# A change to a kernel

A Trainium2 kernel in raw Bass. Each change is traced through the code before it is run; then its result is given, and at the end why.

## The inputs

The reference program's inputs, by name, type and shape:

~~~text
L0_attn_X: float32 [8, 256, 128]
L0_attn_ln1_w: float32 [2, 128]
L0_attn_ln1_b: float32 [2, 128]
L0_attn_ln2_w: float32 [2, 128]
L0_attn_ln2_b: float32 [2, 128]
L0_attn_WQ: float32 [2, 8, 128, 16]
L0_attn_WK: float32 [2, 8, 128, 16]
L0_attn_WV: float32 [2, 8, 128, 16]
L0_attn_gn_w: float32 [2, 128]
L0_attn_gn_b: float32 [2, 128]
L0_attn_WG: float32 [2, 128, 128]
L0_attn_WO: float32 [2, 128, 128]
L0_attn_ffn_w1: float32 [2, 128, 512]
L0_attn_ffn_b1: float32 [2, 512]
L0_attn_ffn_w2: float32 [2, 512, 128]
L0_attn_ffn_b2: float32 [2, 128]
L0_ffn_w_gate: int32 [384, 128]
L0_ffn_w_up: int32 [384, 128]
L0_ffn_w_down: int32 [128, 384]
~~~

## The kernel

This version passes the check below. Parts that the changes do not touch are left out, as marked.

~~~python
from contextlib import ExitStack
import numpy as np
import concourse.bass as bass
from concourse import mybir
F32 = mybir.dt.float32
I32 = mybir.dt.int32
ALU = mybir.AluOpType
ACT = mybir.ActivationFunctionType
AX_X = mybir.AxisListType.X
P = 128
B, S, D = 8, 256, 128
L, H = 2, 8
HD = D // H
FFN = 512
HID = 384
T = S // P
G = 4
NF = FFN // P
NS = HID // P
EPS = 1e-5
QSCALE = float(np.float32(1.0 / 127.0))
LAST_LAG = 3
N_ITER = B + LAST_LAG
LOOP_START = LAST_LAG + 1
LN1W, LN1B, LN2W, LN2B, GNB, B1 = 0, L, 2 * L, 3 * L, 4 * L, 5 * L
NVEC = 5 * L + L * NF
def constants():
    half = HD // 2
    pos = np.arange(S, dtype=np.float64)
    scale = ((np.arange(0, HD, 2) + 0.4 * HD) / (1.4 * HD))[None, :] ** (pos / 64)[:, None]
    ang = pos[:, None] * (1.0 / 10000.0 ** (np.arange(half, dtype=np.float64) / half))[None, :]
    gamma = 1.0 - np.exp(np.linspace(np.log(1.0 / 32), np.log(1.0 / 64), H))
    sign = np.tile([-1.0, 1.0], half)
# ... lines 34 to 50 left out
IDENT, CAUSAL, SAMEHEAD, HEADMEAN, EVENODD = 0, P, 2 * P, 3 * P, 3 * P + H
NMASK = 3 * P + H + 2
def retention_kernel(nc, x, ln1_w, ln1_b, ln2_w, ln2_b, WQ, WK, WV, gn_w, gn_b, WG, WO,
# ... lines 54 to 56 left out
    with ctx:
        def sb(name, shape, dt=F32):
            return ctx.enter_context(nc.sbuf_tensor(name, shape, dt))
        def sem(name):
            return ctx.enter_context(nc.semaphore(name))
        def sem2(name):
            return [sem(f"{name}{s}") for s in range(L)]
# ... lines 64 to 90 left out
        nrm = [sb(f"nrm{s}", [P, T, D]) for s in range(L)]
        xT = [sb(f"xT{s}", [P, S]) for s in range(L)]
# ... lines 93 to 118 left out
        SC = ctx.enter_context(nc.psum_tensor("SC", [P, G, 512], F32))
        A = [ctx.enter_context(nc.psum_tensor(f"A{s}", [P, 512], F32)) for s in range(L)]
        F = [ctx.enter_context(nc.psum_tensor(f"F{k}", [P, 512], F32)) for k in range(2)]
# ... lines 122 to 130 left out
        x_turned, xT_ready, qkv_done, g_done, rot_parts, qk_ready, v_ready, g_ready = (
            sem2(n) for n in ("x_turned", "xT_ready", "qkv_done", "g_done", "rot_parts", "qk_ready", "v_ready", "g_ready"))
        qk_turned, qkT_ready, state_done, scores_done, state_ready, y_done, yT_ready, ysq_ready = (
            sem2(n) for n in ("qk_turned", "qkT_ready", "state_done", "scores_done", "state_ready", "y_done", "yT_ready", "ysq_ready"))
        gvar_done, gvar_ready, grstd_ready, grstd_turned, grstdT_ready, grstd_spread, ys_ready, z_ready, o_done, yres_ready = (
            sem2(n) for n in ("gvar_done", "gvar_ready", "grstd_ready", "grstd_turned", "grstdT_ready", "grstd_spread",
                              "ys_ready", "z_ready", "o_done", "yres_ready"))
        scores_first, scores_second = sem2("scores_first"), sem2("scores_second")
        yb_ready, y_turned, y2T_ready, ffn2_done, x1_ready = (
            sem2(n) for n in ("yb_ready", "y_turned", "y2T_ready", "ffn2_done", "ffn_out"))
        ffn1_done = [[sem(f"ffn1_done{s}_{k}") for k in range(2)] for s in range(L)]
        h_ready = [[sem(f"h_ready{s}_{k}") for k in range(2)] for s in range(L)]
        xn_kept, s_turned, snT_ready, down_done, side_ready, ybx_ready, stored = (
            sem(n) for n in ("xn_kept", "s_turned", "snT_ready", "down_done", "side_ready", "ybx_ready", "stored"))
        gu_done = [sem(f"gu_done{k}") for k in range(NS)]
        sg_ready = [sem(f"sg_ready{k}") for k in range(NS)]
        sh_ready = [sem(f"sh_ready{k}") for k in range(NS)]
        def on(j):
            return not isinstance(j, int) or 0 <= j < B
        def wait(eng, s, value):
            if isinstance(value, int):
                if value > 0:
                    eng.wait_ge(s, value)
            else:
                eng.wait_ge(s, value)
        def passed(eng, s, j):
            wait(eng, s, j + 1)
        def bank_free(eng, *users):
            for s, j in users:
                if on(j):
                    passed(eng, s, j)
                    return
        def run(eng, iteration):
            for i in range(LOOP_START):
                iteration(i)
            with eng.Fori(LOOP_START, B - 1) as i:
                iteration(i)
            for i in range(B - 1, N_ITER):
                iteration(i)
        col = lambda k: vcol[:, k:k + 1]
        ident = msk[:, IDENT:IDENT + P]
        vp_flat = [vpad[s][:, :, :, :, :].rearrange("p t g a k -> p t g (a k)") for s in range(L)]
        def v_heads(s, t):
            v = vpad[s][:, t, :, :, :]
            return v[:, :, 0::3, :]
        SIDE_BANK = [1, 0, 0]
        FFN_BANK = [[1, 0], [0, 1]]
        MASK_ORDER = [[(2, 3), (0, 1)], [(0, 1), (2, 3)]]
        def tiles_of(buf, j):
            return buf[:, bass.ds(j * T, T), :]
        def tile_of(buf, j):
            return lambda t: buf[:, bass.ds(j * T + t, 1), :].rearrange("p a d -> p (a d)")
        block = ctx.enter_context(nc.Block())
        @block.sync
        def _(sp):
# ... lines 186 to 194 left out
            for k, W in enumerate((w_gate, w_up)):
                sp.dma_start(qint[k][:, :, :], W.rearrange("(n p) d -> p n d", p=P)).then_inc(ld_q, 16)
            sp.dma_start(qint[2][:, :, :], w_down.rearrange("p (n q) -> p n q", n=NS)).then_inc(ld_q, 16)
            for s in range(L):
                sp.dma_start(gw[s][:, :], gn_w[s:s + 1, :].partition_broadcast(T * H)).then_inc(ld_gw[s], 16)
            for k, W in enumerate((WQ, WK, WV)):
                sp.dma_start(wqkv[1][:, k, :, :], W[1].rearrange("h d k -> d h k")).then_inc(ld_qkv[1], 16)
            o_v = out.rearrange("b (t p) d -> p (b t) d", p=P)
            def iteration(i):
                j = i - 3
                if on(j):
                    passed(sp, x1_ready[1], j)
                    sp.dma_start(o_v[:, bass.ds(j * T, T), :], osb[:, :, :]).then_inc(stored, 16)
            run(sp, iteration)
            sp.wait_ge(stored, 16 * B)
        @block.scalar
        def _(act):
            act.dma_start(wg[0][:, :], WG[0]).then_inc(ld_wg[0], 16)
            act.dma_start(wo[0][:, :], WO[0]).then_inc(ld_wo[0], 16)
            act.dma_start(xall[:, T:, :], x.rearrange("b (t p) d -> p (b t) d", p=P)[:, T:, :]).then_inc(ld_x, 16)
            act.dma_start(spr[:, :, :], spread.rearrange("p (t d) -> p t d", t=T)).then_inc(ld_spr, 16)
            for s in range(L):
                act.dma_start(w1[s][:, :], ffn_w1[s]).then_inc(ld_w1[s], 16)
                act.dma_start(w2[s][:, :, :], ffn_w2[s].rearrange("(n p) d -> p n d", p=P)).then_inc(ld_w2[s], 16)
                act.dma_start(b2[s][:, :], ffn_b2[s:s + 1, :].partition_broadcast(P)).then_inc(ld_b2[s], 16)
            act.dma_start(wg[1][:, :], WG[1]).then_inc(ld_wg[1], 16)
            act.dma_start(wo[1][:, :], WO[1]).then_inc(ld_wo[1], 16)
            def x_affine(s, j):
                passed(act, x_turned[s], j)
                wait(act, g_done[s], j)
                nc.scalar.activation(xT[s][:, :], A[s][:, 0:S], ACT.Identity, bias=col(LN1B + s),
                                     scale=col(LN1W + s)).then_inc(xT_ready[s], 1)
            def keep_xn(j):
                passed(act, ln_done[0], j)
                nc.scalar.activation(tiles_of(lin[0], j), xn[:, :, :], ACT.Copy).then_inc(xn_kept, 1)
            def gate(s, j):
                passed(act, g_done[s], j)
                wait(act, z_ready[s], j)
                nc.scalar.activation(gT[s][:, :], A[s][:, 0:S], ACT.Silu).then_inc(g_ready[s], 1)
            def values(s, j):
                passed(act, rot_parts[s], j)
                wait(act, y_done[s], j)
                for t in range(T):
                    v = nc.scalar.activation(v_heads(s, t), SC[:, 2 * s + t, 2 * D:3 * D].rearrange(
                        "p (g a k) -> p g a k", g=G, a=2), ACT.Copy)
                v.then_inc(v_ready[s], 1)
            def qk_evacuate(s, j):
                passed(act, qk_turned[s], j)
                wait(act, y_done[s], j)
                nc.scalar.activation(qT[s][:, :], A[s][:, 0:S], ACT.Copy)
                for r in range(2):
                    k = nc.scalar.activation(kT[s][:, r, :], A[s][:, S:2 * S], ACT.Identity,
                                             scale=msk[:, EVENODD + r:EVENODD + r + 1])
                k.then_inc(qkT_ready[s], 1)
            def y_evacuate(s, j):
                passed(act, y_done[s], j)
                wait(act, ys_ready[s], j)
                nc.scalar.activation(yT[s][:, :], A[s][:, 0:S], ACT.Copy).then_inc(yT_ready[s], 1)
                wait(act, gvar_done[s], j)
                nc.scalar.activation(ysq[s][:, :], A[s][:, 0:S], ACT.Square).then_inc(ysq_ready[s], 1)
            def y_affine(s, j):
                passed(act, y_turned[s], j)
                wait(act, ffn1_done[s][1], j)
                nc.scalar.activation(y2T[s][:, :], F[s][:, 0:S], ACT.Identity, bias=col(LN2B + s),
                                     scale=col(LN2W + s)).then_inc(y2T_ready[s], 1)
            def ffn_silu(s, k, j):
                wait(act, ffn2_done[s], j)
                passed(act, ffn1_done[s][k], j)
                for r in range(2):
                    n = 2 * k + r
                    h = nc.scalar.activation(hT[s][:, n, :], F[FFN_BANK[s][k]][:, r * S:(r + 1) * S], ACT.Silu,
                                             bias=col(B1 + s * NF + n))
                h.then_inc(h_ready[s][k], 1)
            def side_input(j):
                passed(act, s_turned, j)
                wait(act, gu_done[NS - 1], j)
                nc.scalar.activation(snT[:, :], F[1][:, 0:S], ACT.Copy).then_inc(snT_ready, 1)
            def side_silu(k, j):
                passed(act, gu_done[k], j)
                wait(act, sh_ready[k], j)
                nc.scalar.activation(sg[:, k, :], F[SIDE_BANK[k]][:, 0:S], ACT.Silu).then_inc(sg_ready[k], 1)
            def iteration(i):
                j0, j1, j2, j3 = i, i - 1, i - 2, i - 3
                if on(j0):
                    x_affine(0, j0)
                    side_input(j0)
                    gate(0, j0)
                    keep_xn(j0)
                if on(j1):
                    y_affine(0, j1)
                if on(j0):
                    values(0, j0)
                if on(j3):
                    y_evacuate(1, j3)
                if on(j1):
                    ffn_silu(0, 0, j1)
                    ffn_silu(0, 1, j1)
                if on(j0):
                    side_silu(0, j0)
                    qk_evacuate(0, j0)
                    side_silu(1, j0)
                    side_silu(2, j0)
                if on(j2):
                    x_affine(1, j2)
                    gate(1, j2)
                if on(j3):
                    y_affine(1, j3)
                if on(j2):
                    values(1, j2)
                if on(j0):
                    y_evacuate(0, j0)
                if on(j3):
                    ffn_silu(1, 0, j3)
                    ffn_silu(1, 1, j3)
                if on(j2):
                    qk_evacuate(1, j2)
            act.wait_ge(vec_ready, 1)
            act.wait_ge(pad_ready, 1)
            run(act, iteration)
        @block.gpsimd
        def _(pool):
            nc.gpsimd.memset(half[:, :], -0.5)
            nc.gpsimd.memset(eps[:, :], EPS).then_inc(half_ready, 1)
            for s in range(L):
                last = nc.gpsimd.memset(vpad[s][:, :, :, :, :], 0.0)
            last.then_inc(pad_ready, 1)
            pool.wait_ge(half_ready, 1)
            def ln_root(k, j):
                passed(pool, ln_mv[k], j)
                nc.gpsimd.tensor_tensor(ve[k][:, :], mv[k][:, :, 1], eps[:, :], ALU.add).then_inc(ln_eps[k], 1)
                passed(pool, ln_eps[k], j)
                wait(pool, ln_done[k], j)
                nc.gpsimd.tensor_tensor(rs[k][:, :], ve[k][:, :], half[:, 0:T], ALU.pow).then_inc(ln_rstd[k], 1)
            def rotate_sum(s, j):
                passed(pool, rot_parts[s], j)
                wait(pool, state_done[s], j)
                nc.gpsimd.tensor_tensor(qk[s][:, :, :], rcos[s][:, :, :], rsin[s][:, :, :], ALU.add).then_inc(qk_ready[s], 1)
            def group_root(s, j):
                passed(pool, gvar_ready[s], j)
                wait(pool, grstd_turned[s], j)
                nc.gpsimd.tensor_tensor(grs[s][:, :], gve[s][:, :], half[:, :], ALU.pow).then_inc(grstd_ready[s], 1)
            def residual_plus_bias(s, j):
                passed(pool, yres_ready[s], j)
                wait(pool, x1_ready[s], j)
                nc.gpsimd.tensor_tensor(yb[s][:, :, :], yres[s][:, :, :],
                                        b2[s][:, :].unsqueeze(1).broadcast_to([P, T, D]), ALU.add).then_inc(yb_ready[s], 1)
                if s == L - 1:
                    passed(pool, yb_ready[s], j)
                    passed(pool, side_ready, j)
                    nc.gpsimd.tensor_tensor(ybx[:, :, :], yb[s][:, :, :], tiles_of(xall, j),
                                            ALU.add).then_inc(ybx_ready, 1)
            def iteration(i):
                j0, j1, j2, j3 = i, i - 1, i - 2, i - 3
                if on(j0):
                    rotate_sum(0, j0)
                if on(j1):
                    residual_plus_bias(0, j1)
                if on(j3):
                    group_root(1, j3)
                if on(j1):
                    ln_root(2, j1)
                if on(j3):
                    ln_root(4, j3)
                if on(j2):
                    rotate_sum(1, j2)
                if on(i + 1):
                    ln_root(0, i + 1)
                if on(j0):
                    group_root(0, j0)
                if on(i + 1):
                    ln_root(1, i + 1)
                if on(j3):
                    residual_plus_bias(1, j3)
                if on(j0):
                    ln_root(3, j0)
            pool.wait_ge(ld_b2[0], 16)
            pool.wait_ge(ld_b2[1], 16)
            ln_root(0, 0)
            ln_root(1, 0)
            run(pool, iteration)
        @block.vector
        def _(dve):
            def ln_statistics(k, src, j):
                wait(dve, ln_eps[k], j)
                if not isinstance(j, int):
                    passed(dve, ld_x, j)
                for t in range(T):
                    b = nc.vector.bn_stats(st[k][:, t, :], src(t))
                b.then_inc(ln_stats[k], 1)
                dve.wait_ge(ld_x, 32)
                passed(dve, ln_stats[k], j)
                for t in range(T):
                    b = nc.vector.bn_aggr(mv[k][:, t, :], st[k][:, t, :])
                b.then_inc(ln_mv[k], 1)
            def ln_normalise(k, dst, src, j):
                passed(dve, ln_rstd[k], j)
                for t in range(T):
                    b = nc.vector.tensor_scalar(dst[:, t, :], src(t), mv[k][:, t, 0:1], rs[k][:, t:t + 1],
                                                ALU.subtract, ALU.mult)
                b.then_inc(ln_done[k], 1)
            def tile(buf):
                return lambda t: buf[:, t, :]
            def input_stats(j):
                ln_statistics(0, tile_of(xall, j), j)
            def input_norm(j):
                if not (isinstance(j, int) and j == 0):
                    passed(dve, s_turned, j - 1)
                    passed(dve, xn_kept, j - 1)
                ln_normalise(0, xn, tile_of(xall, j), j)
            def ln1_stats(s, j):
                if s == 1:
                    dve.wait_ge(ld_x, 32)
                passed(dve, [ln_done[0], x1_ready[0]][s], j)
                ln_statistics(1 + s, tile(xn) if s == 0 else tile_of(lin[s], j), j)
            def ln1_norm(s, j):
                wait(dve, x_turned[s], j)
                ln_normalise(1 + s, nrm[s], tile(xn) if s == 0 else tile_of(lin[s], j), j)
            def rotate(s, j):
                passed(dve, qkv_done[s], j)
                wait(dve, qk_ready[s], j)
                q = SC[:, 2 * s:2 * s + 2, 0:2 * D]
                nc.vector.tensor_tensor(rcos[s][:, :, :], q, rot[:, 0, :, :], ALU.mult)
                for t in range(T):
                    pairs = SC[:, 2 * s + t, 0:2 * D].rearrange("p (n a) -> p n a", a=2)[:, :, ::-1]
                    r = nc.vector.tensor_tensor(rsin[s][:, t, :].rearrange("p (n a) -> p n a", a=2), pairs,
                                                rot[:, 1, t, :].rearrange("p (n a) -> p n a", a=2), ALU.mult)
                r.then_inc(rot_parts[s], 1)
            def mask_state(s, j):
                passed(dve, state_done[s], j)
                wait(dve, y_done[s], j)
                nc.vector.tensor_tensor(stm[s][:, :], A[s][:, 0:D], msk[:, SAMEHEAD:SAMEHEAD + P],
                                        ALU.mult).then_inc(state_ready[s], 1)
            def mask_scores(s, k, j):
                if k == 0:
                    passed(dve, scores_done[s], j)
                    wait(dve, y_done[s], j)
                causal = msk[:, CAUSAL:CAUSAL + P].unsqueeze(1).broadcast_to([P, 2 * T, P])
                for g in MASK_ORDER[s][k]:
                    m = nc.vector.tensor_tensor(sc[s][:, g, :, :], SC[:, g, :].rearrange("p (a n) -> p a n", n=P),
                                                causal, ALU.mult)
                m.then_inc([scores_first, scores_second][k][s], 1)
            def group_variance(s, j):
                passed(dve, gvar_done[s], j)
                wait(dve, grstd_ready[s], j)
                nc.vector.tensor_scalar(gve[s][:, :], A[s][:, 0:T * H], EPS, None, ALU.add).then_inc(gvar_ready[s], 1)
            def group_rstd(s, j):
                passed(dve, grstd_turned[s], j)
                wait(dve, grstd_spread[s], j)
                nc.vector.tensor_copy(grT[s][:, :], A[s][0:T * H, 0:P]).then_inc(grstdT_ready[s], 1)
            def gate_y(s, j):
                passed(dve, grstd_spread[s], j)
                passed(dve, yT_ready[s], j)
                nc.vector.tensor_tensor(ys[s][:, :], A[s][:, 0:S], yT[s][:, :], ALU.mult).then_inc(ys_ready[s], 1)
                passed(dve, ys_ready[s], j)
                passed(dve, g_ready[s], j)
                wait(dve, o_done[s], j)
                nc.vector.scalar_tensor_tensor(out=zT[s][:, :], in0=ys[s][:, :], scalar=col(GNB + s), in1=gT[s][:, :],
                                               op0=ALU.add, op1=ALU.mult).then_inc(z_ready[s], 1)
            def add_residual(s, j):
                passed(dve, o_done[s], j)
                if s == 0:
                    passed(dve, xn_kept, j)
                wait(dve, yb_ready[s], j)
                nc.vector.tensor_tensor(yres[s][:, :, :], A[s][:, 0:S].rearrange("p (t d) -> p t d", t=T),
                                        tiles_of(lin[s], j), ALU.add).then_inc(yres_ready[s], 1)
            def ln2_stats(s, j):
                passed(dve, yres_ready[s], j)
                ln_statistics(3 + s, tile(yres[s]), j)
            def ln2_norm(s, j):
                wait(dve, y_turned[s], j)
                ln_normalise(3 + s, nrm2[s], tile(yres[s]), j)
            def layer0_out(j):
                passed(dve, ffn2_done[0], j)
                passed(dve, yb_ready[0], j)
                nc.vector.tensor_tensor(tiles_of(lin[1], j), F[1][:, 0:S].rearrange("p (t d) -> p t d", t=T),
                                        yb[0][:, :, :], ALU.add).then_inc(x1_ready[0], 1)
            def layer1_out(j):
                passed(dve, ffn2_done[1], j)
                passed(dve, ybx_ready, j)
                if on(j - 1):
                    wait(dve, stored, 16 * j)
                nc.vector.tensor_tensor(osb[:, :, :], F[1][:, 0:S].rearrange("p (t d) -> p t d", t=T),
                                        ybx[:, :, :], ALU.add).then_inc(x1_ready[1], 1)
            def side_product(k, j):
                passed(dve, sg_ready[k], j)
                wait(dve, down_done, j)
                nc.vector.tensor_tensor(sh[:, k, :], F[SIDE_BANK[k]][:, S:2 * S], sg[:, k, :], ALU.mult).then_inc(sh_ready[k], 1)
            def side_out(j):
                passed(dve, down_done, j)
                nc.vector.tensor_tensor(tiles_of(xall, j), F[0][:, 0:S].rearrange("p (t d) -> p t d", t=T),
                                        tiles_of(xall, j), ALU.add).then_inc(side_ready, 1)
            def side_weights():
                dve.wait_ge(ld_q, 48)
                for k in range(3):
                    q = nc.vector.tensor_scalar(qflt[k][:, :, :], qint[k][:, :, :], QSCALE, None, ALU.mult)
                q.then_inc(qflt_ready, 1)
            def side_weights_out():
                dve.wait_ge(sw_turned, 1)
                for k in range(2):
                    nc.vector.tensor_copy(sw[k][:, :, :], SC[:, 2 + k, 0:NS * P].rearrange("p (n q) -> p n q", n=NS))
                nc.vector.tensor_copy(sw[2][:, :, :], F[0][:, 0:NS * P].rearrange("p (n q) -> p n q", n=NS)).then_inc(sw_ready, 1)
            def centre_values(s):
                dve.wait_ge(ld_qkv[s], 48)
                nc.vector.tensor_reduce(vmean[s][:, :], wqkv[s][:, 2, :, :], AX_X, ALU.add).then_inc(wv_sum[s], 1)
                dve.wait_ge(wv_sum[s], 1)
                nc.vector.tensor_scalar(vmean[s][:, :], vmean[s][:, :], -1.0 / HD, None, ALU.mult).then_inc(wv_mean[s], 1)
                dve.wait_ge(wv_mean[s], 1)
                nc.vector.tensor_tensor(wqkv[s][:, 2, :, :], wqkv[s][:, 2, :, :],
                                        vmean[s][:, :].unsqueeze(2).broadcast_to([P, H, HD]), ALU.add).then_inc(wv_ready[s], 1)
            def spread_weights(s):
                dve.wait_ge(ld_gw[s], 16)
                nc.vector.tensor_tensor(gspread[s][:, :, :], spr[:, :, :],
                                        gw[s][:, :].unsqueeze(1).broadcast_to([T * H, T, D]), ALU.mult).then_inc(gspread_ready[s], 1)
            def iteration(i):
                j0, j1, j2, j3 = i, i - 1, i - 2, i - 3
                if on(j1):
                    ln2_norm(0, j1)
                if on(j0):
                    rotate(0, j0)
                if isinstance(i, int) and i == 0:
                    side_weights_out()
                if on(i + 1):
                    input_stats(i + 1)
                if on(j3):
                    group_variance(1, j3)
                if on(j0):
                    side_product(0, j0)
                    side_product(1, j0)
                    mask_state(0, j0)
                if on(j3):
                    group_rstd(1, j3)
                if on(j1):
                    layer0_out(j1)
                    ln1_stats(1, j1)
                if on(j3):
                    gate_y(1, j3)
                if on(j0):
                    side_product(2, j0)
                    mask_scores(0, 0, j0)
                if on(j3):
                    add_residual(1, j3)
                    ln2_stats(1, j3)
                if on(j0):
                    mask_scores(0, 1, j0)
                if on(j1):
                    ln1_norm(1, j1)
                if on(j3):
                    ln2_norm(1, j3)
                if on(j2):
                    rotate(1, j2)
                if on(i + 1):
                    input_norm(i + 1)
                    ln1_stats(0, i + 1)
                if on(j0):
                    group_variance(0, j0)
                    side_out(j0)
                if on(j2):
                    mask_state(1, j2)
                if on(i + 1):
                    ln1_norm(0, i + 1)
                if on(j0):
                    group_rstd(0, j0)
                if on(j3):
                    layer1_out(j3)
                if on(j0):
                    gate_y(0, j0)
                if on(j2):
                    mask_scores(1, 0, j2)
                if on(j0):
                    add_residual(0, j0)
                    ln2_stats(0, j0)
                if on(j2):
                    mask_scores(1, 1, j2)
            dve.wait_ge(ld_x, 32)
            input_stats(0)
            dve.wait_ge(vec_turned, 1)
            nc.vector.tensor_copy(vcol[:, :], A[0][:, 0:NVEC]).then_inc(vec_ready, 1)
            input_norm(0)
            ln1_stats(0, 0)
            ln1_norm(0, 0)
            centre_values(0)
            dve.wait_ge(ld_spr, 16)
            spread_weights(0)
            side_weights()
            spread_weights(1)
            centre_values(1)
            dve.wait_ge(ld_rot, 16)
            run(dve, iteration)
        @block.tensor
        def _(pe):
            mm = nc.tensor.matmul
            def x_turn(s, j):
                passed(pe, ln_done[1 + s], j)
                bank_free(pe, (yres_ready[s], j - 1))
                for t in range(T):
                    m = nc.tensor.transpose(A[s][:, t * P:(t + 1) * P], nrm[s][:, t, :], ident)
                m.then_inc(x_turned[s], 1)
            def project(s, j):
                passed(pe, xT_ready[s], j)
                for t in range(T):
                    m = mm(SC[:, 2 * s + t, 0:3 * D], xT[s][:, t * P:(t + 1) * P],
                           wqkv[s][:, :, :, :].rearrange("p c h k -> p (c h k)"), start=True, stop=True)
                m.then_inc(qkv_done[s], 1)
                mm(A[s][:, 0:S], wg[s][:, :], xT[s][:, :], start=True, stop=True).then_inc(g_done[s], 1)
            def qk_turn(s, j):
                passed(pe, qk_ready[s], j)
                passed(pe, g_ready[s], j)
                for c in range(2):
                    for t in range(T):
                        m = nc.tensor.transpose(A[s][:, (c * T + t) * P:(c * T + t + 1) * P],
                                                qk[s][:, t, c * D:(c + 1) * D], ident)
                m.then_inc(qk_turned[s], 1)
            def state(s, j):
                passed(pe, qkT_ready[s], j)
                passed(pe, v_ready[s], j)
                mm(A[s][:, 0:D], qk[s][:, 0, D:2 * D], v_heads(s, 0), start=True, stop=True).then_inc(state_done[s], 1)
            def scores(s, r, t, j):
                for g in range(G):
                    rows = slice(32 * g, 32 * g + 32)
                    m = mm(SC[:, g, (r * T + t) * P:(r * T + t + 1) * P], kT[s][rows, r, t * P:(t + 1) * P],
                           qT[s][rows, t * P:(t + 1) * P], start=True, stop=True)
                if (r, t) == (1, T - 1):
                    m.then_inc(scores_done[s], 1)
            def attend(s, j):
                passed(pe, scores_first[s], j)
                passed(pe, scores_second[s], j)
                passed(pe, state_ready[s], j)
                for r in range(2):
                    for t in range(T):
                        for g in range(G):
                            head = vp_flat[s][:, t, g, 32 * r:32 * r + 32]
                            mm(A[s][32 * g:32 * g + 32, t * P:(t + 1) * P], head, sc[s][:, g, r * T + t, :],
                               start=(r == 0 and t == 0), stop=(r == 1 and t == 0), skip_group_check=True)
                mm(A[s][:, P:2 * P], stm[s][:, :], qT[s][:, P:2 * P], start=False, stop=True,
                   skip_group_check=True).then_inc(y_done[s], 1)
            def variance(s, j):
                passed(pe, ysq_ready[s], j)
                for t in range(T):
                    m = mm(A[s][:, t * H:(t + 1) * H], ysq[s][:, t * P:(t + 1) * P], msk[:, HEADMEAN:HEADMEAN + H],
                           start=True, stop=True)
                m.then_inc(gvar_done[s], 1)
            def rstd_turn(s, j):
                passed(pe, grstd_ready[s], j)
                nc.tensor.transpose(A[s][0:T * H, 0:P], grs[s][:, :], ident).then_inc(grstd_turned[s], 1)
            def rstd_spread(s, j):
                passed(pe, grstdT_ready[s], j)
                for t in range(T):
                    m = mm(A[s][:, t * P:(t + 1) * P], gspread[s][:, t, :], grT[s][:, :], start=True, stop=True)
                m.then_inc(grstd_spread[s], 1)
            def project_out(s, j):
                passed(pe, z_ready[s], j)
                for t in range(T):
                    m = mm(A[s][:, t * P:(t + 1) * P], zT[s][:, t * P:(t + 1) * P], wo[s][:, :], start=True, stop=True)
                m.then_inc(o_done[s], 1)
            def y_turn(s, j):
                passed(pe, ln_done[3 + s], j)
                for t in range(T):
                    m = nc.tensor.transpose(F[s][:, t * P:(t + 1) * P], nrm2[s][:, t, :], ident)
                m.then_inc(y_turned[s], 1)
            def ffn_in(s, k, j):
                for r in range(2):
                    n = 2 * k + r
                    m = mm(F[FFN_BANK[s][k]][:, r * S:(r + 1) * S], w1[s][:, n * P:(n + 1) * P], y2T[s][:, :], start=True, stop=True)
                m.then_inc(ffn1_done[s][k], 1)
            def ffn_out(s, t, j):
                passed(pe, h_ready[s][0], j)
                passed(pe, h_ready[s][1], j)
                for n in range(NF):
                    m = mm(F[1][:, t * P:(t + 1) * P], hT[s][:, n, t * P:(t + 1) * P], w2[s][:, n, :],
                           start=(n == 0), stop=(n == NF - 1))
                if t == T - 1:
                    m.then_inc(ffn2_done[s], 1)
            def side_turn(j):
                passed(pe, ln_done[0], j)
                for t in range(T):
                    m = nc.tensor.transpose(F[1][:, t * P:(t + 1) * P], xn[:, t, :], ident)
                m.then_inc(s_turned, 1)
            def side_in(k, j):
                passed(pe, snT_ready, j)
                b = F[SIDE_BANK[k]]
                mm(b[:, 0:S], sw[0][:, k, :], snT[:, :], start=True, stop=True)
                mm(b[:, S:2 * S], sw[1][:, k, :], snT[:, :], start=True, stop=True).then_inc(gu_done[k], 1)
            def side_down(j):
                for k in range(NS):
                    passed(pe, sh_ready[k], j)
                for t in range(T):
                    for k in range(NS):
                        m = mm(F[0][:, t * P:(t + 1) * P], sh[:, k, t * P:(t + 1) * P], sw[2][:, k, :],
                               start=(k == 0), stop=(k == NS - 1))
                m.then_inc(down_done, 1)
            def side_weights():
                pe.wait_ge(qflt_ready, 1)
                for k in range(3):
                    b = [SC[:, 2, :], SC[:, 3, :], F[0][:, :]][k]
                    for n in range(NS):
                        m = nc.tensor.transpose(b[:, n * P:(n + 1) * P], qflt[k][:, n, :], ident)
                m.then_inc(sw_turned, 1)
                pe.wait_ge(sw_ready, 1)
            def iteration(i):
                j0, j1, j2, j3 = i, i - 1, i - 2, i - 3
                if on(j0):
                    x_turn(0, j0)
                    bank_free(pe, (x1_ready[1], j3 - 1), (x1_ready[0], j1 - 1), (sh_ready[0], j0 - 1))
                    side_turn(j0)
                    bank_free(pe, (scores_first[1], j3), (scores_second[0], j0 - 1))
                    project(0, j0)
                if isinstance(i, int) and i == 0:
                    side_weights()
                if on(j1):
                    bank_free(pe, (side_ready, j0 - 1))
                    y_turn(0, j1)
                if on(j3):
                    attend(1, j3)
                if on(j1):
                    passed(pe, y2T_ready[0], j1)
                    bank_free(pe, (snT_ready, j0), (x1_ready[1], j3 - 1))
                    ffn_in(0, 0, j1)
                    ffn_in(0, 1, j1)
                if on(j3):
                    variance(1, j3)
                if on(j0):
                    bank_free(pe, (h_ready[0][0], j1), (snT_ready, j0))
                    side_in(0, j0)
                    qk_turn(0, j0)
                    bank_free(pe, (h_ready[0][1], j1), (side_ready, j0 - 1))
                    side_in(1, j0)
                    state(0, j0)
                    bank_free(pe, (scores_second[1], j3), (scores_second[0], j0 - 1))
                    scores(0, 0, 0, j0)
                if on(j1):
                    bank_free(pe, (sh_ready[0], j0), (h_ready[0][0], j1))
                    ffn_out(0, 0, j1)
                if on(j0):
                    scores(0, 0, 1, j0)
                if on(j1):
                    ffn_out(0, 1, j1)
                if on(j3):
                    rstd_turn(1, j3)
                if on(j0):
                    scores(0, 1, 0, j0)
                if on(j3):
                    rstd_spread(1, j3)
                if on(j0):
                    bank_free(pe, (sh_ready[1], j0))
                    side_in(2, j0)
                    scores(0, 1, 1, j0)
                if on(j3):
                    project_out(1, j3)
                if on(j2):
                    x_turn(1, j2)
                    bank_free(pe, (scores_first[0], j0), (scores_second[1], j3))
                    project(1, j2)
                if on(j3):
                    bank_free(pe, (x1_ready[0], j1), (x1_ready[1], j3 - 1))
                    y_turn(1, j3)
                if on(j0):
                    attend(0, j0)
                if on(j3):
                    passed(pe, y2T_ready[1], j3)
                    bank_free(pe, (sh_ready[2], j0), (h_ready[0][1], j1), (h_ready[1][0], j3 - 1))
                    ffn_in(1, 0, j3)
                    ffn_in(1, 1, j3)
                if on(j0):
                    variance(0, j0)
                if on(j2):
                    qk_turn(1, j2)
                if on(j0):
                    bank_free(pe, (h_ready[1][0], j3), (sh_ready[2], j0))
                    side_down(j0)
                if on(j2):
                    state(1, j2)
                    bank_free(pe, (scores_second[0], j0), (scores_second[1], j3))
                    scores(1, 0, 0, j2)
                if on(j3):
                    ffn_out(1, 0, j3)
                if on(j2):
                    scores(1, 0, 1, j2)
                if on(j3):
                    ffn_out(1, 1, j3)
                if on(j0):
                    rstd_turn(0, j0)
                if on(j2):
                    scores(1, 1, 0, j2)
                if on(j0):
                    rstd_spread(0, j0)
                if on(j2):
                    scores(1, 1, 1, j2)
                if on(j0):
                    project_out(0, j0)
            pe.wait_ge(ld_msk, 16)
            pe.wait_ge(ld_vec, 16 * 6)
            nc.tensor.transpose(A[0][:, 0:NVEC], vrow[:, :], msk[0:NVEC, IDENT:IDENT + NVEC]).then_inc(vec_turned, 1)
            pe.wait_ge(vec_ready, 1)
            for s in range(L):
                pe.wait_ge(ld_wg[s], 16)
                pe.wait_ge(ld_wo[s], 16)
                pe.wait_ge(ld_w1[s], 16)
                pe.wait_ge(ld_w2[s], 16)
# ... lines 793 to 795 left out
_INS = ["L0_attn_X", "L0_attn_ln1_w", "L0_attn_ln1_b", "L0_attn_ln2_w", "L0_attn_ln2_b", "L0_attn_WQ", "L0_attn_WK",
        "L0_attn_WV", "L0_attn_gn_w", "L0_attn_gn_b", "L0_attn_WG", "L0_attn_WO", "L0_attn_ffn_w1", "L0_attn_ffn_b1",
        "L0_attn_ffn_w2", "L0_attn_ffn_b2", "L0_ffn_w_gate", "L0_ffn_w_up", "L0_ffn_w_down"]
def kernel(**inputs):
# ... lines 800 to 804 left out
    for name, a in given:
        arrays[f"in_{name}"] = a
        args.append(nc.dram_tensor(f"in_{name}", a.shape, mybir.dt.from_np(a.dtype), kind="ExternalInput").ap())
    out = nc.dram_tensor("out", (B, S, D), F32, kind="ExternalOutput").ap()
# ... lines 809 to 812 left out
~~~

## The check

Each version is built for the chip and then run in the instruction-level simulator with its race detector on. The run must end, and the outputs must be finite and agree with the reference within bounds. A version can fail by a data race, a semaphore race, a deadlock, NaN or inf, wrong values, a read of memory that it has not written, or a refusal by the build. The simulator fills memory that was never written with NaN and refuses most reads of bytes that still belong to an earlier tile.

## Change 1, to the kernel above

~~~diff
--- before.py
+++ after.py
@@ -19,7 +19,7 @@
 NS = HID // P
 EPS = 1e-5
 QSCALE = float(np.float32(1.0 / 127.0))
-LAST_LAG = 3
+LAST_LAG = 2
 N_ITER = B + LAST_LAG
 LOOP_START = LAST_LAG + 1
 LN1W, LN1B, LN2W, LN2B, GNB, B1 = 0, L, 2 * L, 3 * L, 4 * L, 5 * L
@@ -201,7 +201,7 @@
                 sp.dma_start(wqkv[1][:, k, :, :], W[1].rearrange("h d k -> d h k")).then_inc(ld_qkv[1], 16)
             o_v = out.rearrange("b (t p) d -> p (b t) d", p=P)
             def iteration(i):
-                j = i - 3
+                j = i - 2
                 if on(j):
                     passed(sp, x1_ready[1], j)
                     sp.dma_start(o_v[:, bass.ds(j * T, T), :], osb[:, :, :]).then_inc(stored, 16)
@@ -222,7 +222,7 @@
             def x_affine(s, j):
                 passed(act, x_turned[s], j)
                 wait(act, g_done[s], j)
-                nc.scalar.activation(xT[s][:, :], A[s][:, 0:S], ACT.Identity, bias=col(LN1B + s),
+                nc.scalar.activation(xT[s][:, :], F[1][:, S:2 * S], ACT.Identity, bias=col(LN1B + s),
                                      scale=col(LN1W + s)).then_inc(xT_ready[s], 1)
             def keep_xn(j):
                 passed(act, ln_done[0], j)
@@ -274,18 +274,18 @@
                 wait(act, sh_ready[k], j)
                 nc.scalar.activation(sg[:, k, :], F[SIDE_BANK[k]][:, 0:S], ACT.Silu).then_inc(sg_ready[k], 1)
             def iteration(i):
-                j0, j1, j2, j3 = i, i - 1, i - 2, i - 3
+                j0, j1, j2 = i, i - 1, i - 2
                 if on(j0):
                     x_affine(0, j0)
                     side_input(j0)
                     gate(0, j0)
                     keep_xn(j0)
+                if on(j2):
+                    y_evacuate(1, j2)
                 if on(j1):
                     y_affine(0, j1)
                 if on(j0):
                     values(0, j0)
-                if on(j3):
-                    y_evacuate(1, j3)
                 if on(j1):
                     ffn_silu(0, 0, j1)
                     ffn_silu(0, 1, j1)
@@ -294,20 +294,20 @@
                     qk_evacuate(0, j0)
                     side_silu(1, j0)
                     side_silu(2, j0)
-                if on(j2):
-                    x_affine(1, j2)
-                    gate(1, j2)
-                if on(j3):
-                    y_affine(1, j3)
-                if on(j2):
-                    values(1, j2)
+                if on(j1):
+                    x_affine(1, j1)
+                    gate(1, j1)
                 if on(j0):
                     y_evacuate(0, j0)
-                if on(j3):
-                    ffn_silu(1, 0, j3)
-                    ffn_silu(1, 1, j3)
-                if on(j2):
-                    qk_evacuate(1, j2)
+                if on(j2):
+                    y_affine(1, j2)
+                if on(j1):
+                    values(1, j1)
+                if on(j2):
+                    ffn_silu(1, 0, j2)
+                    ffn_silu(1, 1, j2)
+                if on(j1):
+                    qk_evacuate(1, j1)
             act.wait_ge(vec_ready, 1)
             act.wait_ge(pad_ready, 1)
             run(act, iteration)
@@ -344,27 +344,27 @@
                     nc.gpsimd.tensor_tensor(ybx[:, :, :], yb[s][:, :, :], tiles_of(xall, j),
                                             ALU.add).then_inc(ybx_ready, 1)
             def iteration(i):
-                j0, j1, j2, j3 = i, i - 1, i - 2, i - 3
+                j0, j1, j2 = i, i - 1, i - 2
                 if on(j0):
                     rotate_sum(0, j0)
                 if on(j1):
                     residual_plus_bias(0, j1)
-                if on(j3):
-                    group_root(1, j3)
+                if on(j2):
+                    group_root(1, j2)
                 if on(j1):
                     ln_root(2, j1)
-                if on(j3):
-                    ln_root(4, j3)
-                if on(j2):
-                    rotate_sum(1, j2)
+                if on(j2):
+                    ln_root(4, j2)
+                if on(j1):
+                    rotate_sum(1, j1)
                 if on(i + 1):
                     ln_root(0, i + 1)
                 if on(j0):
                     group_root(0, j0)
                 if on(i + 1):
                     ln_root(1, i + 1)
-                if on(j3):
-                    residual_plus_bias(1, j3)
+                if on(j2):
+                    residual_plus_bias(1, j2)
                 if on(j0):
                     ln_root(3, j0)
             pool.wait_ge(ld_b2[0], 16)
@@ -506,7 +506,7 @@
                 nc.vector.tensor_tensor(gspread[s][:, :, :], spr[:, :, :],
                                         gw[s][:, :].unsqueeze(1).broadcast_to([T * H, T, D]), ALU.mult).then_inc(gspread_ready[s], 1)
             def iteration(i):
-                j0, j1, j2, j3 = i, i - 1, i - 2, i - 3
+                j0, j1, j2 = i, i - 1, i - 2
                 if on(j1):
                     ln2_norm(0, j1)
                 if on(j0):
@@ -515,56 +515,56 @@
                     side_weights_out()
                 if on(i + 1):
                     input_stats(i + 1)
-                if on(j3):
-                    group_variance(1, j3)
+                if on(j2):
+                    group_variance(1, j2)
                 if on(j0):
                     side_product(0, j0)
                     side_product(1, j0)
                     mask_state(0, j0)
-                if on(j3):
-                    group_rstd(1, j3)
+                if on(j2):
+                    group_rstd(1, j2)
                 if on(j1):
                     layer0_out(j1)
                     ln1_stats(1, j1)
-                if on(j3):
-                    gate_y(1, j3)
+                if on(j2):
+                    gate_y(1, j2)
+                if on(j1):
+                    ln1_norm(1, j1)
                 if on(j0):
                     side_product(2, j0)
                     mask_scores(0, 0, j0)
-                if on(j3):
-                    add_residual(1, j3)
-                    ln2_stats(1, j3)
+                if on(j2):
+                    add_residual(1, j2)
+                    ln2_stats(1, j2)
                 if on(j0):
                     mask_scores(0, 1, j0)
-                if on(j1):
-                    ln1_norm(1, j1)
-                if on(j3):
-                    ln2_norm(1, j3)
-                if on(j2):
-                    rotate(1, j2)
+                if on(j2):
+                    ln2_norm(1, j2)
+                if on(j1):
+                    rotate(1, j1)
                 if on(i + 1):
                     input_norm(i + 1)
                     ln1_stats(0, i + 1)
                 if on(j0):
                     group_variance(0, j0)
                     side_out(j0)
-                if on(j2):
-                    mask_state(1, j2)
+                if on(j1):
+                    mask_state(1, j1)
                 if on(i + 1):
                     ln1_norm(0, i + 1)
                 if on(j0):
                     group_rstd(0, j0)
-                if on(j3):
-                    layer1_out(j3)
+                if on(j2):
+                    layer1_out(j2)
                 if on(j0):
                     gate_y(0, j0)
-                if on(j2):
-                    mask_scores(1, 0, j2)
+                if on(j1):
+                    mask_scores(1, 0, j1)
                 if on(j0):
                     add_residual(0, j0)
                     ln2_stats(0, j0)
-                if on(j2):
-                    mask_scores(1, 1, j2)
+                if on(j1):
+                    mask_scores(1, 1, j1)
             dve.wait_ge(ld_x, 32)
             input_stats(0)
             dve.wait_ge(vec_turned, 1)
@@ -585,9 +585,8 @@
             mm = nc.tensor.matmul
             def x_turn(s, j):
                 passed(pe, ln_done[1 + s], j)
-                bank_free(pe, (yres_ready[s], j - 1))
-                for t in range(T):
-                    m = nc.tensor.transpose(A[s][:, t * P:(t + 1) * P], nrm[s][:, t, :], ident)
+                for t in range(T):
+                    m = nc.tensor.transpose(F[1][:, S + t * P:S + (t + 1) * P], nrm[s][:, t, :], ident)
                 m.then_inc(x_turned[s], 1)
             def project(s, j):
                 passed(pe, xT_ready[s], j)
@@ -595,6 +594,7 @@
                     m = mm(SC[:, 2 * s + t, 0:3 * D], xT[s][:, t * P:(t + 1) * P],
                            wqkv[s][:, :, :, :].rearrange("p c h k -> p (c h k)"), start=True, stop=True)
                 m.then_inc(qkv_done[s], 1)
+                bank_free(pe, (yres_ready[s], j - 1))
                 mm(A[s][:, 0:S], wg[s][:, :], xT[s][:, :], start=True, stop=True).then_inc(g_done[s], 1)
             def qk_turn(s, j):
                 passed(pe, qk_ready[s], j)
@@ -691,27 +691,29 @@
                 m.then_inc(sw_turned, 1)
                 pe.wait_ge(sw_ready, 1)
             def iteration(i):
-                j0, j1, j2, j3 = i, i - 1, i - 2, i - 3
-                if on(j0):
+                j0, j1, j2 = i, i - 1, i - 2
+                if on(j0):
+                    bank_free(pe, (x1_ready[1], j2 - 1), (x1_ready[0], j1 - 1), (sh_ready[0], j0 - 1))
                     x_turn(0, j0)
-                    bank_free(pe, (x1_ready[1], j3 - 1), (x1_ready[0], j1 - 1), (sh_ready[0], j0 - 1))
                     side_turn(j0)
-                    bank_free(pe, (scores_first[1], j3), (scores_second[0], j0 - 1))
+                if on(j1):
+                    project_out(0, j1)
+                if on(j0):
+                    bank_free(pe, (scores_first[1], j2), (scores_second[0], j0 - 1))
                     project(0, j0)
                 if isinstance(i, int) and i == 0:
                     side_weights()
+                if on(j2):
+                    attend(1, j2)
                 if on(j1):
                     bank_free(pe, (side_ready, j0 - 1))
                     y_turn(0, j1)
-                if on(j3):
-                    attend(1, j3)
-                if on(j1):
                     passed(pe, y2T_ready[0], j1)
-                    bank_free(pe, (snT_ready, j0), (x1_ready[1], j3 - 1))
+                    bank_free(pe, (snT_ready, j0), (x1_ready[1], j2 - 1))
                     ffn_in(0, 0, j1)
                     ffn_in(0, 1, j1)
-                if on(j3):
-                    variance(1, j3)
+                if on(j2):
+                    variance(1, j2)
                 if on(j0):
                     bank_free(pe, (h_ready[0][0], j1), (snT_ready, j0))
                     side_in(0, j0)
@@ -719,7 +721,7 @@
                     bank_free(pe, (h_ready[0][1], j1), (side_ready, j0 - 1))
                     side_in(1, j0)
                     state(0, j0)
-                    bank_free(pe, (scores_second[1], j3), (scores_second[0], j0 - 1))
+                    bank_free(pe, (scores_second[1], j2), (scores_second[0], j0 - 1))
                     scores(0, 0, 0, j0)
                 if on(j1):
                     bank_free(pe, (sh_ready[0], j0), (h_ready[0][0], j1))
@@ -728,59 +730,57 @@
                     scores(0, 0, 1, j0)
                 if on(j1):
                     ffn_out(0, 1, j1)
-                if on(j3):
-                    rstd_turn(1, j3)
+                if on(j2):
+                    rstd_turn(1, j2)
                 if on(j0):
                     scores(0, 1, 0, j0)
-                if on(j3):
-                    rstd_spread(1, j3)
+                if on(j2):
+                    rstd_spread(1, j2)
                 if on(j0):
                     bank_free(pe, (sh_ready[1], j0))
                     side_in(2, j0)
                     scores(0, 1, 1, j0)
-                if on(j3):
-                    project_out(1, j3)
-                if on(j2):
-                    x_turn(1, j2)
-                    bank_free(pe, (scores_first[0], j0), (scores_second[1], j3))
-                    project(1, j2)
-                if on(j3):
-                    bank_free(pe, (x1_ready[0], j1), (x1_ready[1], j3 - 1))
-                    y_turn(1, j3)
+                if on(j1):
+                    x_turn(1, j1)
+                if on(j2):
+                    project_out(1, j2)
+                if on(j1):
+                    bank_free(pe, (scores_first[0], j0), (scores_second[1], j2))
+                    project(1, j1)
                 if on(j0):
                     attend(0, j0)
-                if on(j3):
-                    passed(pe, y2T_ready[1], j3)
-                    bank_free(pe, (sh_ready[2], j0), (h_ready[0][1], j1), (h_ready[1][0], j3 - 1))
-                    ffn_in(1, 0, j3)
-                    ffn_in(1, 1, j3)
+                if on(j2):
+                    bank_free(pe, (x1_ready[0], j1), (x1_ready[1], j2 - 1))
+                    y_turn(1, j2)
+                    passed(pe, y2T_ready[1], j2)
+                    bank_free(pe, (sh_ready[2], j0), (h_ready[0][1], j1), (h_ready[1][0], j2 - 1))
+                    ffn_in(1, 0, j2)
+                    ffn_in(1, 1, j2)
                 if on(j0):
                     variance(0, j0)
-                if on(j2):
-                    qk_turn(1, j2)
-                if on(j0):
-                    bank_free(pe, (h_ready[1][0], j3), (sh_ready[2], j0))
+                if on(j1):
+                    qk_turn(1, j1)
+                if on(j0):
+                    bank_free(pe, (h_ready[1][0], j2), (sh_ready[2], j0))
                     side_down(j0)
-                if on(j2):
-                    state(1, j2)
-                    bank_free(pe, (scores_second[0], j0), (scores_second[1], j3))
-                    scores(1, 0, 0, j2)
-                if on(j3):
-                    ffn_out(1, 0, j3)
-                if on(j2):
-                    scores(1, 0, 1, j2)
-                if on(j3):
-                    ffn_out(1, 1, j3)
+                if on(j1):
+                    state(1, j1)
+                    bank_free(pe, (scores_second[0], j0), (scores_second[1], j2))
+                    scores(1, 0, 0, j1)
+                if on(j2):
+                    ffn_out(1, 0, j2)
+                if on(j1):
+                    scores(1, 0, 1, j1)
+                if on(j2):
+                    ffn_out(1, 1, j2)
                 if on(j0):
                     rstd_turn(0, j0)
-                if on(j2):
-                    scores(1, 1, 0, j2)
+                if on(j1):
+                    scores(1, 1, 0, j1)
                 if on(j0):
                     rstd_spread(0, j0)
-                if on(j2):
-                    scores(1, 1, 1, j2)
-                if on(j0):
-                    project_out(0, j0)
+                if on(j1):
+                    scores(1, 1, 1, j1)
             pe.wait_ge(ld_msk, 16)
             pe.wait_ge(ld_vec, 16 * 6)
             nc.tensor.transpose(A[0][:, 0:NVEC], vrow[:, :], msk[0:NVEC, IDENT:IDENT + NVEC]).then_inc(vec_turned, 1)
~~~

### Trace

1. Hunks in order.
 - `LAST_LAG` 3 to 2: `N_ITER` = 10, `LOOP_START` = 3, so trips 0..2, 3..6 in `Fori`, then 7..9.
 - sync: the store of batch j is issued at i = j+2.
 - `x_affine`: reads `F[1][:, S:2 * S]` instead of `A[s][:, 0:S]`.
 - scalar order: layer 1 first half on j1, second half on j2; `y_evacuate(1, j2)` moves ahead of `y_affine(0, j1)`.
 - gpsimd and vector orders: same relabelling; `ln1_norm(1, j1)` moves before `side_product(2, j0)`.
 - `x_turn`: writes `F[1][:, S + t * P:S + (t + 1) * P]`; its wait on `yres_ready[s]` goes.
 - `project`: that wait now stands before the `A[s]` gate matmul.
 - tensor order: `bank_free` before `x_turn(0, j0)`; `project_out(0, j1)` moves to the next trip; `x_turn(1, j1)` stands before `project_out(1, j2)`.

2. Deadlock around the moved `project_out(0, j1)`. At trip i, PE needs `ln_done[1]` for batch i, produced by DVE's `ln1_norm(0, i + 1)` in trip i-1. It needs `x1_ready[1]` for i-3, produced by `layer1_out(j2)` in DVE trip i-1. Both precede DVE's `add_residual(0, j0)` of trip i-1, which waits on `o_done[0]`. `z_ready[0]` for i-1 comes from `gate_y(0, j0)`, again before that add. PE can therefore reach the projection, and DVE resumes. Pool stands at `ln_root(3, j0)` meanwhile, and nothing PE needs before the projection comes later on Pool. No cycle here.

3. Does the rest of trip i close on itself? `project(0, j0)` waits on `scores_first[1]` for i-2, from `mask_scores(1, 0, j1)` in DVE trip i-1, before the add. The gate matmul then waits on `yres_ready[0]` for i-1, satisfied after the projection just issued. ACT's `gate(0, j0)` follows, then `y_evacuate(1, j2)` needs `attend(1, j2)`, issued next on PE. `attend` needs `scores_second[1]` for i-2, the last item of DVE trip i-1. `y_turn(0, j1)` needs DVE's first item of trip i. For the second half, `x_turn(1, j1)` needs `ln_done[2]`, which DVE reaches after `gate_y(1, j2)`, whose spread PE issued earlier. `project(1, j1)` needs `scores_first[0]` and `yres_ready[1]` for i-2, both following from earlier PE work. `y_turn(1, j2)` needs Pool's `ln_root(4, j2)`, ahead of `rotate_sum(1, j1)` on Pool. No cycle.

4. Edge trips. i = 1: the bank wait falls through to `sh_ready[0]` for batch 0; F1's last reader in trip 0 is `side_product(0, 0)`, so it is right. i = 2: it falls to `x1_ready[0]` for batch 0. F1's upper half was written once more in trip 1 by `x_turn(1, 0)`; PE's own `project(1, 0)` waited on `xT_ready[1]`, so that read is over. i = 3: `x1_ready[1]` for 0. i = 5: `x1_ready[1]` for 2. i = 8: j0 is off, `project_out(0, 7)` still runs, and `ffn_in(0, 0, 7)` waits on `x1_ready[1]` for 5. i = 9: `y_turn(1, 7)` waits on `x1_ready[1]` for 6. These counts are right. The store uses batch i-2, matching `layer1_out(j2)`.

5. Bank A[0] with the moved projection. `rstd_spread(0, i-1)` leaves A0 for `gate_y`, whose read precedes `z_ready[0]`. `project_out(0, j1)` overwrites A0; `add_residual` reads it; the gate matmul waits on `yres_ready`. Closed. `zT[0]` is protected by `wait(dve, o_done[s], j)` in `gate_y`.

6. Bank F1 at `x_turn(1, j1)`. The earlier content is `ffn_out(0, ..., j1)`, read by `layer0_out(j1)`. DVE reads it before `ln1_stats(1, j1)`, which waits on `x1_ready[0]`, and then `ln1_norm(1, j1)`; PE's wait on `ln_done[2]` therefore covers it. Next on PE are `project_out(1, j2)` on A1 and `project(1, j1)`, which waits on `xT_ready[1]`. Only afterwards is F1 written again, by `y_turn(1, j2)`. In layer 1 the F1 read by ACT has no PE write beside it. Closed.

7. Bank F1 at `x_turn(0, j0)`. `F` tensors are `[P, 512]` F32, 2048 bytes per partition, one full bank each. With S = 256, columns 256..511 take `x_turn`, columns 0..255 take `side_turn`. The PE lines are:
 `m.then_inc(x_turned[s], 1)`, then in `side_turn` `passed(pe, ln_done[0], j)` and two transposes to `F[1][:, t * P:(t + 1) * P]`.
 ACT does `passed(act, x_turned[s], j)` and then reads `F[1][:, S:2 * S]` on all 128 partitions.
 Can the ACT read and the PE write be simultaneous? The `ln_done[0]` wait is no barrier: `ln1_stats(0, j)` already waited on it before `ln_done[1]` could rise. PE does not wait on `xT_ready[0]` until `project(0, j0)`, after `side_turn`. ACT does not wait on `s_turned` until `side_input`, after `x_affine`. So no semaphore orders this pair in either direction.

8. Numbers: trip 0, `x_turned[0]` reaches 1; ACT waits for value 1 and `g_done[0]` for 0, skipped by `if value > 0`. PE's next instruction is already free to write columns 0..127 of the same bank. Trip 4: `x_turned[0]` at 5, ACT's `g_done[0]` wait for 4 was met a trip earlier; PE again goes straight on. The pair recurs in every trip with j0 on. The byte ranges are disjoint, so the values would survive a byte-level view. The Trainium skill's PSUM page says, however, that the rule is bank times 32-partition quadrant, not address: a TensorE write and a ScalarE read at disjoint columns of one bank raise `PSUM_COLLISION`, with wrong data for the reader.

9. Is such a pair already tolerated in the passing version? There `x_turn` used A[0] and `side_turn` F[1], two banks. Other neighbours are kept apart: `values` waits on `rot_parts` before reading the SC banks that `rotate` reads; `side_product` waits on `sg_ready`; `ffn_in(s, 1)` goes to the other bank while `ffn_silu(s, 0)` reads; `ffn_out` signals only after t = 1; `mask_scores` releases bank pairs. Every printed pair checked is ordered per bank, so the new pair is the exception and not a habit of the kernel.

10. Remaining places. `side_input` reads F1 low after `s_turned`; ACT order puts it after `x_affine`; PE's next F1 write is behind `snT_ready` and `xT_ready`. `xT[0]` reuse is covered by `wait(act, g_done[s], j)`. The `nrm[s]` reuse is covered by `wait(dve, x_turned[s], j)`. Operands are legal: transposes write F32 PSUM inside one bank, and ACT may read PSUM. The matmul flags of the new transposes clear bits in F1, but no accumulation group is open in that bank then.

11. Weighing. Slot counts, edge trips and the queue orders close without a cycle. The fault that stands is step 7's pair: `side_turn` writing F[1] beside `x_affine(0, j0)` reading F[1], unordered from trip 0 on. It is met before any value could be compared. The remaining doubt is whether the detector judges by bank or only by bytes; the forecast is a PSUM bank conflict, reported as a data race.

Verdict before the run: it fails with a data race (chance of passing: 14 in 100).

### Result

The version failed with a data race.

~~~text
PsumBankConflict: PSUM bank conflict (core 0): Activation READ(F1) and the earlier PE WRITE(F1) both use PSUM bank 7, partitions 0-31, and nothing orders them: the earlier instruction is PE instruction #5 and engine Activation is only synchronized with PE instructions through #3.
Prior Instruction I-1543 :  PE Matmult out=[dt.float32@F1_set+128:[[512, 128], [1, 128]]] in=[dt.float32@msk_set:[[394, 128], [1, 128]], dt.float32@xn_set+128:[[256, 128], [1, 128]]] start_tensor_calc=True stop_tensor_calc=True is_transpose=True tile_size=(128, 128) tile_position=(0, 0)  update:S[s_turned]++1
Current Instruction I-117 : ACT Activation wait:S[x_turned0]>=1 out=[dt.float32@xT0_set:[[256, 128], [1, 256]]] in=[dt.float32@F1_set+256:[[512, 128], [1, 256]], dt.float32@vcol_set+2:[[18, 128], [1, 1]], dt.float32@vcol_set:[[18, 128], [1, 1]], 0] func=ActivationFunctionType.Identity  update:S[xT_ready0]++1
~~~

## Trying a fix

Step 7 found this pair. PE instruction #5 is the last `side_turn` transpose, raising `s_turned`; the `Activation` read of F1 waits only on `x_turned0`, hence #3. Both use bank 7. Issuing `side_turn` before `x_turn` puts both writes behind the existing wait.

~~~diff
--- before.py
+++ after.py
@@ -695,6 +695,6 @@
                 if on(j0):
                     bank_free(pe, (x1_ready[1], j2 - 1), (x1_ready[0], j1 - 1), (sh_ready[0], j0 - 1))
+                    side_turn(j0)
                     x_turn(0, j0)
-                    side_turn(j0)
                 if on(j1):
                     project_out(0, j1)
~~~

`x_turned[0]` now rises after both pairs of transposes, so `x_affine` starts with no F1 write left behind it. `side_input` follows it on ACT, and `project` waits for `xT_ready[0]` before PE reaches another F1 write. No count or wait changes, and `ln_done[0]` precedes `ln_done[1]`, so no cycle is added. `x_turn(1, j1)` has no such neighbour. The main risk is a second bank conflict elsewhere in the shortened schedule, which the first one hid. Chance of passing: 88 in 100.

The patched version passed the check.

The run confirms that the patched order satisfies the check, including the bank rule and the rest of the shortened schedule; the patched version was not run on a chip. The patch cures the fault: `x_turned[0]` now follows both pairs of writes to F1. It adds no wait and keeps the whole change. It gives up only issuing `x_turn(0, j0)` ahead of `side_turn(j0)`. The printed code shows no other place to mend.

## Why change 1 failed

The rule that decides the case is that two engines must not use one PSUM bank and 32-partition quadrant at once, even at disjoint columns. It comes from the PSUM page of the Trainium skill. Before the change, `x_turn(0, j0)` used `A[0]` and `side_turn` used `F[1]`, so separate banks protected these lines without a semaphore between them.

A chip could be harmed (not run). By that page, accesses that really overlap raise `PSUM_COLLISION` and can give the reader wrong data.

The trace in hindsight. The forecast was right. Step 7 decided it, and step 8 correctly places the pair in trip 0. The message names the second `side_turn` transpose, where step 8 describes the first, columns 0..127; both belong to the same unordered pair. The result settles the doubt in step 11 whether the detector "judges by bank or only by bytes": it judges by bank and quadrant. The failing run does not test the deadlock checks in steps 2 and 3, but the patched version keeps the moved `project_out(0, j1)` and runs to the end.

To carry over. When a change moves a PSUM output into another bank's unused columns, list every engine's accesses to that whole bank that could overlap the new write or its read. Check that semaphore waits, directly or through a chain with queue order, order each cross-engine pair in the same quadrant, even at disjoint columns.
